# A change to a kernel

A Trainium2 kernel in raw Bass. Each change is traced through the code before it is run; then its result is given, and at the end why.

## The inputs

The reference program's inputs, by name, type and shape:

~~~text
x: float32 [4, 512, 512]
ctx_512: float32 [4, 512, 128]
L0_xattn_Wq: float32 [128, 128]
L0_xattn_Wk: float32 [128, 128]
L0_xattn_gamma_raw: float32 []
L0_ffn_router_w: float32 [8, 512]
L0_ffn_gate_w: float32 [8, 1024, 512]
L0_ffn_up_w: float32 [8, 1024, 512]
L0_ffn_down_w: float32 [8, 512, 1024]
~~~

## The kernel

This version passes the check below. Parts that the changes do not touch are left out, as marked.

~~~python
from contextlib import ExitStack
import concourse.bass as bass
from concourse import mybir
from concourse.alu_op_type import AluOpType as ALU
F32, BF16, I32, I8 = mybir.dt.float32, mybir.dt.bfloat16, mybir.dt.int32, mybir.dt.int8
ACT = mybir.ActivationFunctionType
AX = mybir.AxisListType
P = 128
EPS = 1e-5
MAGIC = 1.5 * 2.0 ** 23
LOWEST = -3.0e38
class Chain:
    def __init__(self, eng, sem):
        self.eng, self.sem, self.n = eng, sem, 0
# ... lines 15 to 17 left out
    def note(self, ins):
        ins.then_inc(self.sem, 1)
        self.n += 1
    def settle(self):
        self.eng.wait_ge(self.sem, self.n)
    def after(self, mark):
        self.eng.wait_ge(self.sem, mark)
# ... lines 25 to 28 left out
def build(nc, x, ctxT, wqT, wkT, gamma, routerT, gateT, upT, downT, out):
    B, N, H = x.shape
    D = wqT.shape[0]
    E = routerT.shape[-1]
    I = gateT.shape[-1]
    RT = N // P
    KH, KI = H // P, I // P
    T = B * N
    TT = T // P
    TOPK = 2
    KEEP = max(1, int(N * 0.3))
    ROUNDS = -(-KEEP // 8)
# ... lines 41 to 47 stand in the diff
    WLEN = KH * I
    NW = E * MATS
# ... lines 50 to 56 stand in the diff
    out_t = out.rearrange("b (t p) h -> (b t) p h", p=P)
    x1_t = x1d[:, :].rearrange("(t p) h -> t p h", p=P)
    weights_dram = tuple(w.rearrange("e p k n -> e p (k n)") for w in (gateT, upT, downT))
    ctx = ExitStack()
    with ctx:
        def sb(name, shape, dt=F32):
            return ctx.enter_context(nc.sbuf_tensor(name, shape, dt))
        def sem(name):
            return ctx.enter_context(nc.semaphore(name))
        bank = [ctx.enter_context(nc.psum_tensor(f"bank{i}", [P, 512], F32)) for i in range(8)]
        w8 = sb("w8", [P, NW, WLEN], I8)
        arena_w = sb("arena_w", [P, 2 * MATS * WLEN], BF16)
# ... lines 69 to 73 left out
        ones_f = sb("ones_f", [P, P])
# ... lines 75 to 81 left out
        abs_part = sb("abs_part", [P, NW])
        wmean = sb("wmean", [P, NW])
        wscale = sb("wscale", [P, NW])
        iota_i = sb("iota_i", [P, E + 1 + TILES], I32)
        iota_e = sb("iota_e", [P, E])
# ... lines 87 to 101 stand in the diff
        small = sb("small", [P, 8, TT])
        m_b = sb("m_b", [P, TT, E], BF16)
        st = sb("st", [P, 2, TT, 6])
# ... lines 105 to 109 left out
        b1 = sb("b1", [P, TT])
        a_ln2 = sb("a_ln2", [P, TT])
        b_ln2 = sb("b_ln2", [P, TT])
        now = sb("now", [P, 2, TT])
# ... lines 114 to 121 left out
        m8 = sb("m8", [P, RT, 8])
# ... lines 123 to 125 left out
        stage = [arena_w[:, 2 * s * WLEN:2 * (s + 1) * WLEN].bitcast(F32) for s in range(STAGES)]
        slot_w = arena_w[:, :]
        used = [0]
        def carve(n):
            o = used[0]
            used[0] += n
            assert used[0] <= ARENA, used[0]
            return arena[:, o:o + n]
        x_all = carve(TT * H).rearrange("p (t h) -> p t h", t=TT)
# ... lines 135 to 137 left out
        k_sb = [carve(N) for _ in range(2)]
        sig = carve(RT * N).rearrange("p (t n) -> p t n", t=RT)
        ctx_sb = [carve(N) for _ in range(2)]
        junk = [sig[:, t, :] for t in range(RT)]
        w_junk = arena[:, qk_at:qk_at + WLEN // 4].bitcast(I8)
        used[0] = scratch
        xq_f = carve(TT * ROW).rearrange("p (t h) -> p t h", t=TT)
        xq = xq_f.bitcast(BF16)
# ... lines 146 to 159 stand in the diff
        xT = carve(H // 2).bitcast(BF16).rearrange("p (k n) -> p k n", k=KH)
        relu_sb = [carve(512) for _ in range(2)]
        sq_sb = [carve(512) for _ in range(2)]
        act_sb = carve(I)
# ... lines 164 to 177 left out
        s_masks = sem("masks_made")
        s_pool_order = sem("pool_order")
        s_dve_order = sem("dve_order")
# ... lines 181 to 183 left out
        s_w_in = [sem(f"weights_in{s}") for s in range(STAGES)]
        s_gamma = sem("gamma_sigmoid")
# ... lines 186 to 189 left out
        s_sim_copied = sem("sim_copied")
        s_stats = sem("batch_statistics")
        s_searched = sem("thresholds_searched")
        s_flags = sem("flags_summed")
        s_slow = sem("slow_order")
# ... lines 195 to 200 stand in the diff
        s_ln2 = sem("ln2_coefs")
        s_h = sem("h_ready")
        s_h_max = sem("h_magnitudes")
        s_h_quant = sem("h_quantised")
        s_hT = sem("h_transposed")
        s_hT_copied = sem("h_transpose_copied")
        s_logits = sem("logits_ready")
# ... lines 208 to 212 left out
        s_scattered = sem("rows_scattered")
        s_abs = sem("abs_sums")
# ... lines 215 to 224 stand in the diff
        s_xr_in = [sem(f"routed_rows_in{s}") for s in range(2)]
        s_xt = sem("routed_transposed")
# ... lines 227 to 238 left out
        s_yb = [sem(f"second_rows_in{s}") for s in range(2)]
        s_x1r = [sem(f"x1_back{s}") for s in range(2)]
# ... lines 241 to 252 stand in the diff
        PAIRS = (LOOP_TO - LOOP_FROM) // 2
        @block.sync
        def _(sp):
            for s in s_y_stored:
                sp.sem_inc(s, 16)
            sp.dma_start(wq_sb[:, :], wqT).then_inc(s_const_in, 16)
# ... lines 259 to 269 stand in the diff
                sp.dma_start(ctx_sb[b % 2], ctxT[b]).then_inc(s_ctx_in[b % 2], 16)
                sp.dma_start(x_all[:, b * RT:(b + 1) * RT, :],
# ... lines 272 to 285 stand in the diff
            def step(i, par, store=True, load=True):
                if load:
                    sp.wait_ge(s_xt_copied, i + 1)
                    load_rows(i + 2, par)
# ... lines 290 to 303 left out
            for t in range(TT):
                if t >= 2:
                    sp.wait_ge(s_sum, t - 1)
                else:
                    for u in range(2):
                        sp.wait_ge(s_y_stored[u], 16 + 16 * ((TILES + 1 - u) // 2))
                sp.dma_start(x1r[t % 2], x1_t[t]).then_inc(s_x1r[t % 2], 16)
                if t >= 1:
                    sp.wait_ge(s_sum, t)
                    sp.dma_start(out_t[t - 1], o_sb[(t - 1) % 2]).then_inc(s_out, 16)
            sp.wait_ge(s_sum, TT)
            sp.dma_start(out_t[TT - 1], o_sb[(TT - 1) % 2]).then_inc(s_out, 16)
            sp.wait_ge(s_out, 16 * TT)
        @block.gpsimd
        def _(pool):
            order = Chain(pool, s_pool_order)
            for m in (ident_f, ident_b):
                order.note(pool.memset(m[:, :], 0.0))
# ... lines 322 to 327 stand in the diff
            order.settle()
            for m in (ident_f, ident_b):
                pool.affine_select(out=m[:, :], in_=m[:, :], compare_op=ALU.not_equal, fill=1.0, base=0,
                                   pattern=[[-1, P]], channel_multiplier=1).then_inc(s_masks, 1)
# ... lines 332 to 341 stand in the diff
                    pool.wait_ge(s_slot_free, e - 1)
                order.settle()
                if e:
                    pool.wait_ge(s_expanded, 16 * e)
# ... lines 346 to 377 stand in the diff
                if t >= 2:
                    pool.wait_ge(s_sum, t - 1)
# ... lines 380 to 396 stand in the diff
                    b = 2 * b2 + u
                    q_bank, k_bank = bank[2 * u], bank[2 * u + 1]
                    pe.wait_ge(s_ctx_in[u], 16 * b2 + 16)
                    nc.tensor.matmul(q_bank[:, :], wq_sb[:, :], ctx_sb[u], start=True, stop=True)
                    nc.tensor.matmul(k_bank[:, :], wk_sb[:, :], ctx_sb[u], start=True, stop=True).then_inc(s_qk, 1)
                    pe.wait_ge(s_qk_copied, 2 * b + 2)
                    for t in range(RT):
                        pe.wait_ge(s_sim_copied, RT * b + t + 1)
                        nc.tensor.matmul(bank[4 + t % 2][:, :], q_sb[u][:, t * P:(t + 1) * P], k_sb[u],
                                         start=True, stop=True).then_inc(s_sim, 1)
# ... lines 407 to 440 stand in the diff
                    u, into = t % 2, bank[2 + t % 2]
                    pe.wait_ge(s_h, RT * b + t + 1)
                    pe.wait_ge(s_hT_copied, RT * b + t + 1)
                    for k in range(KH):
                        last = nc.tensor.transpose(into[:, k * P:(k + 1) * P],
                                                   h_sb[half][:, t, k * P:(k + 1) * P], ident_f[:, :])
                    last.then_inc(s_hT, 1)
                    pe.wait_ge(s_hT_copied, 2 + RT * b + t + 1)
                    for k in range(KH):
                        last = nc.tensor.matmul(logit_bank[:, bass.ds((b * RT + t) * E, E)], hT[u][:, k, :],
                                                router_sb[:, k, :], start=(k == 0), stop=(k == KH - 1))
                    last.then_inc(s_logits, 1)
            pe.wait_ge(s_choice, 1)
            rows = TT * E
# ... lines 455 to 459 left out
                                 start=False, stop=(s == TT - 1))
            for t in range(TT):
# ... lines 462 to 472 stand in the diff
                for k in range(KH):
                    last = nc.tensor.transpose(xT_bank[:, k * P:(k + 1) * P], xr[par][:, k * P:(k + 1) * P],
                                               ident_b[:, :])
                last.then_inc(s_xt, 1)
            def gate_up(i):
                e = expert(i)
                at = (e & 1) * (MATS * WLEN)
                pe.wait_ge(s_expanded, e * 16 + 16)
                pe.wait_ge(s_xt_copied, i + 1)
                for hf in range(2):
                    if not (isinstance(i, int) and i == 0):
                        pe.wait_ge(s_act, 2 * i - 1 + hf)
                    for m in range(2):
                        for k in range(KH):
                            last = nc.tensor.matmul(
# ... lines 488 to 491 left out
            def act_T(i, par):
                pe.wait_ge(s_aq, i + 1)
                pe.wait_ge(s_at_copied, i)
                for k in range(KI):
                    last = nc.tensor.transpose(aT_bank[:, k * P:(k + 1) * P], aq[par][:, k * P:(k + 1) * P],
                                               ident_b[:, :])
                last.then_inc(s_at, 1)
            def down(i, par):
# ... lines 500 to 504 left out
                for k in range(KI):
                    last = nc.tensor.matmul(bank[6 + par][:, :], aT[par][:, k, :],
# ... lines 507 to 530 left out
        def _(act):
            for s in act_starts:
# ... lines 533 to 543 stand in the diff
                act.wait_ge(s_gamma, 1)
                nc.scalar.activation(w8[:, bass.ds(k, 1), :], stage[s], ACT.Copy,
                                     scale=wscale[:, bass.ds(k, 1)]).then_inc(s_w8[s], 1)
            with act.Fori(0, B // 2) as b2:
                for u in range(2):
                    b = 2 * b2 + u
                    act.wait_ge(s_qk, b + 1)
                    nc.scalar.copy(q_sb[u], bank[2 * u][:, :]).then_inc(s_qk_copied, 1)
                    nc.scalar.copy(k_sb[u], bank[2 * u + 1][:, :]).then_inc(s_qk_copied, 1)
                    for t in range(RT):
                        act.wait_ge(s_sim, RT * b + t + 1)
# ... lines 555 to 601 stand in the diff
                    nc.scalar.activation(relu_sb[hf], bank[2 * hf][:, :], ACT.Relu).then_inc(s_act_order, 1)
                    act.wait_ge(s_act_order, 2 * i + hf + 1)
# ... lines 604 to 606 left out
            def copy_T(i, par):
# ... lines 608 to 610 left out
                nc.scalar.copy(aT[par].rearrange("p k n -> p (k n)"), bank[5][:, :].bitcast(BF16)).then_inc(s_at_copied, 1)
            def scale_y(i, par):
                act.wait_ge(s_y, 1 + i + 1)
                act.wait_ge(s_osc, i + 1)
                act.wait_ge(s_y_stored[par], 16 + 8 * (i - par))
# ... lines 616 to 633 left out
        def _(dve):
            V = nc.vector
# ... lines 636 to 647 stand in the diff
            V.tensor_scalar(g_ident[:, :], ident_f[:, :], g_half[:, :], None, ALU.mult).then_inc(s_g_ident, 1)
            chain.note(V.memset(low[:, 1, :], LOW_END[1]))
            chain.note(V.memset(high[:, 1, :], HIGH_END[1]))
# ... lines 651 to 657 stand in the diff
                chain.note(V.tensor_tensor(total, even, odd, ALU.add))
                chain.note(V.tensor_tensor(gap, even, odd, ALU.subtract))
                chain(V.tensor_tensor(squares, st[:, g, :, 2], st[:, g, :, 5], ALU.add))
# ... lines 661 to 664 left out
            def inverse_roots(g):
# ... lines 666 to 671 left out
                chain(V.tensor_scalar(y.bitcast(I32), bits.bitcast(I32), -1.0, float(0x5F3759DF), ALU.mult, ALU.add))
                for r in range(3):
                    chain(V.tensor_tensor(t, y, y, ALU.mult))
# ... lines 675 to 687 stand in the diff
                V.tensor_scalar(row(w8, k), stage[s], wscale[:, bass.ds(k, 1)], 1.0,
                                ALU.mult, ALU.min).then_inc(s_w8[s], 1)
            chain.restart()
            with dve.Fori(0, B // 2) as b2:
                for u in range(2):
                    b = 2 * b2 + u
                    dve.wait_ge(s_x_in[u], 16 * b2 + 16)
# ... lines 695 to 697 left out
                    for t in range(RT):
                        dve.wait_ge(s_sim_copied, 2 + RT * b + t + 1)
# ... lines 700 to 756 left out
            with dve.If(any_bad > 0):
                with dve.Fori(0, TT) as i:
                    tile_bad = dve.value_load(flags_i[0:1, bass.ds(i, 1)], min_val=0, max_val=P)
                    with dve.If(tile_bad > 0):
                        slow(V.tensor_copy(below[0], row(sim, i)))
                        for n in range(ROUNDS):
                            slow(V.max(m8[:, 0, :], below[0]))
                            if n < ROUNDS - 1:
                                slow(V.match_replace(below[0], m8[:, 0, :], below[0], LOWEST))
                        c = (KEEP - 1) % 8
                        slow(V.tensor_copy(now[:, 0, bass.ds(i, 1)], m8[:, 0, c:c + 1]))
# ... lines 768 to 823 stand in the diff
                    b = 2 * b2 + u
                    for t in range(RT):
                        dve.wait_ge(s_h, RT * b + t + 1)
# ... lines 827 to 833 left out
                    marks = []
                    for t in range(RT):
                        dve.wait_ge(s_hT, RT * b + t + 1)
# ... lines 837 to 870 left out
            V.tensor_tensor(m_b[:, :, :], rt[:, 6, :, :], rt[:, 10, :, :], ALU.add).then_inc(s_choice, 1)
            chain(V.tensor_tensor(red[:, 7, :], red[:, 3, :], red[:, 4, :], ALU.add))
            chain(V.reciprocal(red[:, 2, :], red[:, 7, :]))
# ... lines 874 to 885 stand in the diff
            for c in range(TOPK):
# ... lines 887 to 932 stand in the diff
                V.tensor_scalar(fs[par], xr_f[par][:, H // 2:H // 2 + 1], expert_c[:, bass.ds(e, 1)], None,
                                ALU.mult).then_inc(s_dve_order, 1)
                V.tensor_copy(xT.rearrange("p k n -> p (k n)"), bank[4][:, 0:H // 2].bitcast(BF16)).then_inc(s_xt_copied, 1)
            def products(i):
                for hf in range(2):
                    dve.wait_ge(s_sq, 2 * i + hf + 1)
# ... lines 939 to 945 stand in the diff
                chain(V.tensor_scalar(top, top, fs[par], EPS, ALU.mult, ALU.max))
                chain(V.reciprocal(inv, top))
                chain(V.tensor_scalar(k, inv, fs[par], 127.0, ALU.mult, ALU.mult))
# ... lines 949 to 951 left out
                V.tensor_scalar(aq[par], act_r, MAGIC, 127.0, ALU.subtract, ALU.min).then_inc(s_aq, 1)
                if not (isinstance(i, int) and i < 2):
                    dve.wait_ge(s_y_copied, 2 + i - 1)
                V.tensor_scalar(osc[par], top, expert_d[:, bass.ds(e, 1)], None, ALU.mult).then_inc(s_osc, 1)
            def step(i, par, more=True):
# ... lines 957 to 982 left out
def kernel(**inputs):
# ... lines 984 to 990 left out
    E, I, H = gate.shape
# ... lines 992 to 1008 left out
    for name in _INS:
        arr = arrays[name]
        feed[name + "_in"] = arr
        args.append(nc.dram_tensor(name + "_in", arr.shape, mb.dt.from_np(arr.dtype), kind="ExternalInput").ap())
# ... lines 1013 to 1016 left out
~~~

## The check

Each version is built for the chip and then run in the instruction-level simulator with its race detector on. The run must end, and the outputs must be finite and agree with the reference within bounds. A version can fail by a data race, a semaphore race, a deadlock, NaN or inf, wrong values, a read of memory that it has not written, or a refusal by the build. The simulator fills memory that was never written with NaN and refuses most reads of bytes that still belong to an earlier tile.

## Change 1, to the kernel above

~~~diff
--- before.py
+++ after.py
@@ -41,7 +41,6 @@
     LOW_END, HIGH_END = (-0.4, 0.545 * N), (1.1, 0.146 * N)
     COUNTS = 6
     TARGET = KEEP - 4.5
-    REGION = T + P
     TILES = T * TOPK // P + E - 1
     ROW = H // 2 + 1
     MATS = 3
@@ -50,7 +49,7 @@
     STAGES = 3
     ARENA = 13328
     SIM_SCALE = 1.0 / (float((D // 4) ** 0.5) * 4)
-    xs = nc.dram_tensor("routed_rows", [E * REGION, ROW], F32)
+    xs = nc.dram_tensor("routed_rows", [TILES * P, ROW], F32)
     ys = nc.dram_tensor("expert_rows", [TILES * P, H], F32)
     x1d = nc.dram_tensor("x1_rows", [T, H], F32)
     x_t = x.rearrange("b (t p) h -> (b t) p h", p=P)
@@ -87,15 +86,14 @@
         iota_p = sb("iota_p", [P, 1])
         iota_t = sb("iota_t", [P, TILES])
         g_ident = sb("g_ident", [P, P])
-        next_row = sb("next_row", [P, E])
+        first_row = sb("first_row", [P, E])
         slots = sb("slots", [P, TT, TOPK], I32)
-        slots_f = sb("slots_f", [P, 3, TT * TOPK])
-        y_slots = sb("y_slots", [P, TT, TOPK], I32)
         combine = sb("combine", [P, TT, TOPK])
-        pad_slots = sb("pad_slots", [P, E], I32)
-        tab = sb("tab", [P, 4, TILES])
-        tab_i = sb("tab_i", [P, 2, TILES], I32)
-        ends = sb("ends", [P, 4, E])
+        zero_rows = sb("zero_rows", [P, ROW])
+        tab = sb("tab", [P, TILES])
+        past = sb("past", [P, TILES, E - 1])
+        tab_i = sb("tab_i", [P, TILES], I32)
+        ends = sb("ends", [P, 3, E])
         ends_i = sb("ends_i", [P, 2, E], I32)
         expert_c = sb("expert_c", [P, E])
         expert_d = sb("expert_d", [P, E])
@@ -146,14 +144,13 @@
         hT = [carve(H).rearrange("p (k n) -> p k n", k=KH) for _ in range(2)]
         used[0] = 0
         rt = carve(14 * TT * E).rearrange("p (n t e) -> p n t e", n=14, t=TT)
-        zero_rows = carve(ROW)
-        h_sb = [arena_w[:, :].bitcast(F32)[:, (MATS * WLEN) // 2 + u * RT * H:(MATS * WLEN) // 2 + (u + 1) * RT * H]
+        h_sb = [w8[:, NW - 4 + 2 * u:NW - 2 + 2 * u, :].rearrange("p k w -> p (k w)").bitcast(F32)
                 .rearrange("p (t h) -> p t h", t=RT) for u in range(2)]
         SIM_MATS = TT * N * 4 // WLEN
         sim = w8[:, NW - SIM_MATS:NW, :].rearrange("p k w -> p (k w)").bitcast(F32).rearrange(
             "p (t n) -> p t n", t=TT)
-        below = [ctx_sb[0], ctx_sb[1], k_sb[0], k_sb[1]]
-        diag = below[0].rearrange("p (t n) -> p t n", t=RT)
+        below = ctx_sb
+        diag = k_sb[0].rearrange("p (t n) -> p t n", t=RT)
         used[0] = 0
         xr_f = [carve(ROW) for _ in range(2)]
         xr = [v.bitcast(BF16) for v in xr_f]
@@ -195,6 +192,7 @@
         s_sig = sem("sigmoids_ready")
         s_adj = sem("adjacency_ready")
         s_diag = sem("row_scales_ready")
+        s_diag_used = sem("row_scales_used")
         s_x1p = sem("x1_summed")
         s_x1 = sem("x1_ready")
         s_x1_stored = sem("x1_stored")
@@ -215,10 +213,9 @@
         s_wsum = sem("weight_sums")
         s_wscale = sem("weight_scales")
         s_w8 = [sem(f"weights_rounded{s}") for s in range(STAGES)]
+        s_zeroed = sem("routed_rows_zeroed")
         s_tables = sem("tile_tables")
         s_xq_free = sem("quantised_rows_left")
-        s_y_slots = sem("expert_row_places")
-        s_padded = sem("regions_padded")
         s_slot_free = sem("weight_slot_free")
         s_clipped = sem("weights_clipped")
         s_expanded = sem("experts_expanded")
@@ -241,12 +238,18 @@
         s_sum = sem("token_sums")
         s_out = sem("out_stored")
         dve_starts = [s_stats, s_wscale, s_h_quant, s_h_quant]
-        act_starts = [s_abs, s_sim_copied, s_sim_copied, s_x1, s_x1, s_hT_copied,
+        act_starts = [s_abs, s_sim_copied, s_sim_copied] + RT * [s_x1] + [s_hT_copied,
                       s_hT_copied, s_y_copied, s_y_copied]
         pe_starts = [s_wsum, s_logits, s_logits, s_y]
         W_SEARCH, W_ADJ = STAGES, STAGES + STAGES * (COUNTS // 2)
-        assert W_ADJ + STAGES * B == NW
-        POOL_CLIPS = [k for k in range(NW) if k < W_ADJ or k % STAGES == 0]
+        W_REST = W_ADJ + 2 * B
+        assert W_REST == NW - 4
+        passing = [(k, k % STAGES) for k in range(W_ADJ)] + [(W_ADJ, 0), (W_ADJ + 1, 1), (W_REST, 2)] + \
+                  [(k, (k - W_ADJ) % 2) for k in range(W_ADJ + 2, W_REST)] + \
+                  [(W_REST + 1, 0), (W_REST + 2, 1), (W_REST + 3, 2)]
+        ADJ_TURN = W_ADJ // STAGES
+        LAST_TURN = [sum(1 for _k, s in passing if s == u) for u in range(STAGES)]
+        POOL_CLIPS = list(range(W_ADJ)) + list(range(W_ADJ, W_REST, 2))
         block = ctx.enter_context(nc.Block())
         LOOP_FROM, LOOP_TO = 2, TILES - 1
         assert (LOOP_TO - LOOP_FROM) % 2 == 0
@@ -259,11 +262,13 @@
             sp.dma_start(wk_sb[:, :], wkT).then_inc(s_const_in, 16)
             sp.dma_start(router_sb[:, :, :], routerT).then_inc(s_const_in, 16)
             sp.dma_start(g_raw[:, :], gamma.to_broadcast([P, 1])).then_inc(s_const_in, 16)
-            def load_weights(k):
+            def load_weights(n):
+                k, s = passing[n]
                 e, m = divmod(k, MATS)
-                if k >= STAGES:
-                    sp.wait_ge(s_w8[k % STAGES], k // STAGES)
-                sp.dma_start(stage[k % STAGES], weights_dram[m][e]).then_inc(s_w_in[k % STAGES], 16)
+                turn = sum(1 for _k, u in passing[:n] if u == s)
+                if turn:
+                    sp.wait_ge(s_w8[s], turn)
+                sp.dma_start(stage[s], weights_dram[m][e]).then_inc(s_w_in[s], 16)
             for b in range(B):
                 if b >= 2:
                     sp.wait_ge(s_stats, 1 + b - 1)
@@ -272,14 +277,16 @@
                              x_t[b * RT:(b + 1) * RT].rearrange("t p h -> p t h")).then_inc(s_x_in[b % 2], 16)
                 if 1 <= b <= STAGES:
                     load_weights(b - 1)
-            for k in range(STAGES, NW):
-                load_weights(k)
+                if b == 1:
+                    sp.wait_ge(s_masks, 9)
+                    sp.dma_start(xs[:, :].rearrange("(t p) r -> p t r", p=P),
+                                 zero_rows[:, :].unsqueeze(1).to_broadcast([P, TILES, ROW])).then_inc(s_zeroed, 16)
+            for n in range(STAGES, NW):
+                load_weights(n)
             sp.wait_ge(s_tables, 1)
             sp.wait_ge(s_scattered, 16 * TT * TOPK)
-            sp.wait_ge(s_padded, 16 * E)
             def load_rows(i, par):
-                row = sp.value_load(tab_i[0:1, 1, bass.ds(i, 1)], min_val=0, max_val=E * REGION - P)
-                sp.dma_start(xr_f[par], xs[bass.ds(row, P), :]).then_inc(s_xr_in[par], 16)
+                sp.dma_start(xr_f[par], xs[bass.ds(i * P, P), :]).then_inc(s_xr_in[par], 16)
             def store_rows(i, par):
                 sp.wait_ge(s_y_copied, 2 + i + 1)
                 sp.dma_start(ys[bass.ds(i * P, P), :], y_sb[par]).then_inc(s_y_stored[par], 16)
@@ -322,6 +329,7 @@
             order.note(pool.memset(tri_b[:, :], 1.0))
             pool.memset(ones_b[:, :], 1.0).then_inc(s_masks, 1)
             pool.memset(ones_f[:, :], 1.0).then_inc(s_masks, 1)
+            pool.memset(zero_rows[:, :], 0.0).then_inc(s_masks, 1)
             pool.iota(iota_i[:, 0:E], pattern=[[1, E]], base=0, channel_multiplier=0).then_inc(s_masks, 1)
             pool.iota(iota_i[:, E:E + 1], pattern=[[1, 1]], base=0, channel_multiplier=1).then_inc(s_masks, 1)
             pool.iota(iota_i[:, E + 1:E + 1 + TILES], pattern=[[1, TILES]], base=0, channel_multiplier=0).then_inc(s_masks, 1)
@@ -332,10 +340,13 @@
             pool.affine_select(out=tri_b[:, :], in_=tri_b[:, :], compare_op=ALU.is_gt, fill=0.0, base=0,
                                pattern=[[1, P]], channel_multiplier=-1).then_inc(s_masks, 1)
             def clip(k):
-                pool.wait_ge(s_w8[k % STAGES], k // STAGES + 1)
+                n, s = next((n, s) for n, (m, s) in enumerate(passing) if m == k)
+                pool.wait_ge(s_w8[s], 1 + sum(1 for _k, u in passing[:n] if u == s))
                 order.note(pool.tensor_scalar(w8[:, k, :], w8[:, k, :], 1.0, -1.0, ALU.min, ALU.max))
             def expand(e):
                 if e >= 2:
+                    if e == 2:
+                        pool.wait_ge(s_tables, 1)
                     end = pool.value_load(ends_i[0:1, 0, e - 2:e - 1], min_val=0, max_val=TILES)
                     pool.wait_ge(s_y, 1 + end)
                     pool.sem_inc(s_slot_free, 1)
@@ -346,32 +357,23 @@
                 o = (e % 2) * MATS * WLEN
                 pool.dma_start(slot_w[:, o:o + MATS * WLEN].rearrange("p (m w) -> p m w", m=MATS),
                                w8[:, e * MATS:(e + 1) * MATS, :]).then_inc(s_expanded, 16)
-            EARLY = 11
-            for k in POOL_CLIPS[:EARLY]:
+            for k in POOL_CLIPS:
                 clip(k)
-            pool.wait_ge(s_clipped, B)
-            expand(0)
             pool.wait_ge(s_slots, 1)
-            order.note(pool.memset(zero_rows, 0.0))
-            order.settle()
+            pool.wait_ge(s_zeroed, 16)
             for t in range(TT):
                 for c in range(TOPK):
                     pool.indirect_dma_start(
                         xs[:, :], bass.IndirectOffsetOnAxis(ap=slots[:, t, c:c + 1], axis=0),
                         xq_f[:, t, :], None).then_inc(s_scattered, 16)
-            pool.wait_ge(s_tables, 1)
-            for e in range(E):
-                pool.indirect_dma_start(
-                    xs[:, :], bass.IndirectOffsetOnAxis(ap=pad_slots[:, e:e + 1], axis=0),
-                    zero_rows, None).then_inc(s_padded, 16)
-            late = list(POOL_CLIPS[EARLY:])
+                if t == TT // 2:
+                    for u in range(2):
+                        pool.wait_ge(s_w8[u], LAST_TURN[u])
+                    expand(0)
+            pool.wait_ge(s_w8[2], LAST_TURN[2])
+            pool.wait_ge(s_clipped, B + 1)
             for e in range(1, E):
-                while late and late[0] < (e + 1) * MATS:
-                    clip(late.pop(0))
                 expand(e)
-                if late:
-                    clip(late.pop(0))
-            pool.wait_ge(s_y_slots, 1)
             for u in range(2):
                 pool.wait_ge(s_y_stored[u], 16 + 16 * ((TILES + 1 - u) // 2))
             for t in range(TT):
@@ -380,17 +382,17 @@
                 for c, (buf, sm) in enumerate(((ya, s_ya), (yb, s_yb))):
                     pool.indirect_dma_start(
                         buf[t % 2], None, ys[:, :],
-                        bass.IndirectOffsetOnAxis(ap=y_slots[:, t, c:c + 1], axis=0)).then_inc(sm[t % 2], 16)
+                        bass.IndirectOffsetOnAxis(ap=slots[:, t, c:c + 1], axis=0)).then_inc(sm[t % 2], 16)
         @block.tensor
         def _(pe):
             for s in pe_starts:
                 pe.sem_inc(s, 1)
             pe.wait_ge(s_const_in, 64)
-            pe.wait_ge(s_masks, 8)
+            pe.wait_ge(s_masks, 9)
             logit_bank, rank_bank = bank[0], bank[1]
-            def weight_sum(k):
-                pe.wait_ge(s_abs, 1 + k + 1)
-                nc.tensor.matmul(bank[7][:, 0:1], ones_f[:, :], abs_part[:, bass.ds(k, 1)],
+            def weight_sum(k, sums, col=0):
+                pe.wait_ge(s_abs, 1 + sums)
+                nc.tensor.matmul(bank[7][:, col:col + 1], ones_f[:, :], abs_part[:, bass.ds(k, 1)],
                                  start=True, stop=True).then_inc(s_wsum, 1)
             with pe.Fori(0, B // 2) as b2:
                 for u in range(2):
@@ -407,34 +409,38 @@
             for k in range(STAGES):
                 if k:
                     pe.wait_ge(s_wscale, 1 + k)
-                weight_sum(k)
+                weight_sum(k, k + 1)
             with pe.Fori(0, COUNTS // 2) as j:
                 for m in range(STAGES):
                     pe.wait_ge(s_wscale, 1 + W_SEARCH + STAGES * j + m)
-                    weight_sum(W_SEARCH + STAGES * j + m)
+                    weight_sum(W_SEARCH + STAGES * j + m, W_SEARCH + STAGES * j + m + 1)
             pe.wait_ge(s_searched, 1)
             nc.tensor.matmul(bank[6][:, 0:TT], ones_f[:, :], bad[:, :], start=True, stop=True).then_inc(s_flags, 1)
             pe.wait_ge(s_g_ident, 1)
-            with pe.Fori(0, B) as b:
+            def x1_sums(b, first=False):
+                pe.wait_ge(s_wscale, 1 + W_ADJ + 2 * b)
                 for m in range(2):
-                    pe.wait_ge(s_wscale, 1 + W_ADJ + STAGES * b + m)
-                    weight_sum(W_ADJ + STAGES * b + m)
+                    weight_sum(W_ADJ + 2 * b + m, W_ADJ + 2 * b + m + (1 if first else 2), m)
                 pe.wait_ge(s_diag, b + 1)
+                for i in range(RT):
+                    pe.wait_ge(s_x1, RT * b + i + 1)
+                    last = nc.tensor.matmul(bank[2 + i][:, :], diag[:, i, :], x_all[:, bass.ds(b * RT + i, 1), :],
+                                            start=True, stop=False)
+                last.then_inc(s_diag_used, 1)
                 pe.wait_ge(s_adj, RT * b + RT)
                 for i in range(RT):
-                    into = bank[4 + i % 2]
-                    pe.wait_ge(s_x1, RT * b + i + 1)
-                    nc.tensor.matmul(into[:, :], diag[:, i, :], x_all[:, bass.ds(b * RT + i, 1), :],
-                                     start=True, stop=False)
-                    nc.tensor.matmul(into[:, :], g_ident[:, :], sig[:, i, :],
-                                     start=False, stop=False)
+                    into = bank[2 + i]
+                    nc.tensor.matmul(into[:, :], g_ident[:, :], sig[:, i, :], start=False, stop=False)
                     for j in range(RT):
-                        last = nc.tensor.matmul(into[:, j * P:(j + 1) * P],
-                                                sig[:, j, i * P:(i + 1) * P],
+                        last = nc.tensor.matmul(into[:, j * P:(j + 1) * P], sig[:, j, i * P:(i + 1) * P],
                                                 g_ident[:, :], start=False, stop=(j == RT - 1))
                     last.then_inc(s_x1p, 1)
-                pe.wait_ge(s_wscale, 1 + W_ADJ + STAGES * b + 2)
-                weight_sum(W_ADJ + STAGES * b + 2)
+            x1_sums(0, first=True)
+            with pe.Fori(1, B) as b:
+                x1_sums(b)
+            pe.wait_ge(s_wscale, 1 + W_REST)
+            for m in range(3):
+                weight_sum(W_REST + m, W_REST + m + 1, m)
             with pe.Fori(0, B // 2) as b2:
                 for b_t in range(2 * RT):
                     b, t, half = 2 * b2 + b_t // RT, b_t % RT, b_t // RT
@@ -462,11 +468,12 @@
                 last = nc.tensor.matmul(rank_bank[:, rows:rows + E], ones_b[:, :], m_b[:, t, :],
                                         start=(t == 0), stop=(t == TT - 1))
             last.then_inc(s_rank, 1)
+            weight_sum(NW - 1, NW)
             xT_bank = bank[4][:, 0:H // 2].bitcast(BF16)
             aT_bank = bank[5][:, :].bitcast(BF16)
             pe.wait_ge(s_tables, 1)
             def expert(i):
-                return pe.value_load(tab_i[0:1, 0, bass.ds(i, 1)], min_val=0, max_val=E - 1)
+                return pe.value_load(tab_i[0:1, bass.ds(i, 1)], min_val=0, max_val=E - 1)
             def rows_T(i, par):
                 pe.wait_ge(s_xr_in[par], 16 * (i // 2) + 16 if isinstance(i, int) else i * 8 + 16 - 8 * par)
                 pe.wait_ge(s_xt_copied, i)
@@ -533,11 +540,11 @@
                 act.sem_inc(s, 1)
             act.wait_ge(s_const_in, 64)
             nc.scalar.activation(g_sig[:, :], g_raw[:, :], ACT.Sigmoid).then_inc(s_gamma, 1)
-            def magnitude(k, s, turn):
+            def magnitude(k, s, turn, sums=None, into=w_junk):
                 act.wait_ge(s_w_in[s], 16 * turn + 16)
-                act.wait_ge(s_abs, k + 1)
+                act.wait_ge(s_abs, k + 1 if sums is None else sums)
                 act.wait_ge(s_gamma, 1)
-                nc.scalar.activation(w_junk, stage[s], ACT.Abs,
+                nc.scalar.activation(into, stage[s], ACT.Abs,
                                      accum_out=abs_part[:, bass.ds(k, 1)]).then_inc(s_abs, 1)
             def rounded(k, s):
                 act.wait_ge(s_wscale, 1 + k + 1)
@@ -555,47 +562,62 @@
                         act.wait_ge(s_gamma, 1)
                         nc.scalar.mul(sim[:, bass.ds(RT * b + t, 1), :], bank[4 + t % 2][:, :],
                                       SIM_SCALE).then_inc(s_sim_copied, 1)
-            def three(k, turn, rounds, between=lambda: None):
+            def three(k, turn):
                 magnitude(k, 0, turn)
                 magnitude(k + 1, 1, turn)
                 rounded(k, 0)
                 magnitude(k + 2, 2, turn)
-                between()
-                if rounds > 1:
-                    rounded(k + 1, 1)
-            three(0, 0, 2)
+                rounded(k + 1, 1)
+            three(0, 0)
             with act.Fori(0, COUNTS // 2) as j:
-                three(W_SEARCH + STAGES * j, 1 + j, 2)
-            with act.Fori(0, B) as b:
-                act.wait_ge(s_searched, 2)
+                three(W_SEARCH + STAGES * j, 1 + j)
+            act.wait_ge(s_searched, 2)
+            def x1_out(b):
+                for t in range(RT):
+                    act.wait_ge(s_x1p, RT * b + t + 1)
+                    act.wait_ge(s_gamma, 1)
+                    nc.scalar.activation(x_all[:, bass.ds(RT * b + t, 1), :], bank[2 + t][:, :], ACT.Identity,
+                                         bias=b1[:, bass.ds(RT * b + t, 1)]).then_inc(s_x1, 1)
+                act.wait_ge(s_x1, RT + RT * b + RT)
+                act.dma_start(x1d[bass.ds(b * N, N), :].rearrange("(t p) h -> p t h", p=P),
+                              x_all[:, bass.ds(RT * b, RT), :]).then_inc(s_x1_stored, 16)
+            def batch(b, first=False):
+                k = W_ADJ + 2 * b
+                for m in range(2):
+                    magnitude(k + m, m, ADJ_TURN + b, k + m + 1 if first else k + m + 2)
+                if not first:
+                    x1_out(b - 1)
                 for t in range(RT):
                     nc.scalar.activation(sig[:, t, :], sim[:, bass.ds(RT * b + t, 1), :], ACT.Sigmoid).then_inc(s_sig, 1)
-                def x1_out():
-                    for t in range(RT):
-                        act.wait_ge(s_x1p, RT * b + t + 1)
-                        act.wait_ge(s_gamma, 1)
-                        nc.scalar.activation(x_all[:, bass.ds(RT * b + t, 1), :], bank[4 + t % 2][:, :], ACT.Identity,
-                                             bias=b1[:, bass.ds(RT * b + t, 1)]).then_inc(s_x1, 1)
-                    act.wait_ge(s_x1, 2 + RT * b + RT)
-                    act.dma_start(x1d[bass.ds(b * N, N), :].rearrange("(t p) h -> p t h", p=P),
-                                  x_all[:, bass.ds(RT * b, RT), :]).then_inc(s_x1_stored, 16)
-                three(W_ADJ + STAGES * b, 1 + COUNTS // 2 + b, 1, between=x1_out)
+                if first:
+                    magnitude(W_REST, 2, ADJ_TURN, k + 3)
+                rounded(k, 0)
+            batch(0, first=True)
+            with act.Fori(1, B) as b:
+                batch(b)
+            x1_out(B - 1)
+            for m in (1, 2):
+                magnitude(W_REST + m, m - 1, ADJ_TURN + B)
             act.wait_ge(s_ln2, 1)
             with act.Fori(0, B // 2) as b2:
-              for u in range(2):
-                b = 2 * b2 + u
-                act.wait_ge(s_h_quant, b + 1)
-                act.wait_ge(s_gamma, 1)
-                for t in range(RT):
-                    at = bass.ds(RT * b + t, 1)
-                    nc.scalar.activation(h_sb[u][:, t, :], x_all[:, at, :], ACT.Identity, bias=b_ln2[:, at],
-                                         scale=a_ln2[:, at]).then_inc(s_h, 1)
-                for t in range(RT):
-                    act.wait_ge(s_hT, RT * b + t + 1)
-                    act.wait_ge(s_logits, RT * b + t + 1)
-                    nc.scalar.copy(hT[t % 2].rearrange("p k n -> p (k n)"), bank[2 + t % 2][:, :]).then_inc(s_hT_copied, 1)
+                for u in range(2):
+                    b = 2 * b2 + u
+                    act.wait_ge(s_h_quant, b + 1)
+                    act.wait_ge(s_gamma, 1)
+                    for t in range(RT):
+                        at = bass.ds(RT * b + t, 1)
+                        nc.scalar.activation(h_sb[u][:, t, :], x_all[:, at, :], ACT.Identity, bias=b_ln2[:, at],
+                                             scale=a_ln2[:, at]).then_inc(s_h, 1)
+                    for t in range(RT):
+                        act.wait_ge(s_hT, RT * b + t + 1)
+                        act.wait_ge(s_logits, RT * b + t + 1)
+                        nc.scalar.copy(hT[t % 2].rearrange("p k n -> p (k n)"), bank[2 + t % 2][:, :]).then_inc(s_hT_copied, 1)
             act.wait_ge(s_rmax, 1)
             nc.scalar.activation(rt[:, 2, :, :], rt[:, 1, :, :], ACT.Exp).then_inc(s_exp, 1)
+            for m, s in ((1, 0), (2, 1), (0, 2)):
+                rounded(W_REST + m, s)
+            magnitude(NW - 1, 2, LAST_TURN[2] - 1, into=w8[:, NW - 1, :])
+            rounded(NW - 1, 2)
             def squares(i):
                 for hf in range(2):
                     act.wait_ge(s_gu, 2 * i + hf + 1)
@@ -636,12 +658,11 @@
             chain = Chain(dve, s_dve_order)
             for s in dve_starts:
                 dve.sem_inc(s, 1)
-            dve.wait_ge(s_masks, 8)
+            dve.wait_ge(s_masks, 9)
             chain.note(V.tensor_copy(iota_e[:, :], iota_i[:, 0:E]))
             chain.note(V.tensor_copy(iota_p[:, :], iota_i[:, E:E + 1]))
             chain.note(V.tensor_copy(iota_t[:, :], iota_i[:, E + 1:E + 1 + TILES]))
             chain.settle()
-            chain.note(V.tensor_scalar(next_row[:, :], iota_e[:, :], float(REGION), None, ALU.mult))
             dve.wait_ge(s_gamma, 1)
             chain.note(V.tensor_scalar(g_half[:, :], g_sig[:, :], 0.5, None, ALU.mult))
             chain(V.tensor_scalar(g_rest[:, :], g_sig[:, :], -1.0, 1.0, ALU.mult, ALU.add))
@@ -651,7 +672,7 @@
             def row(tiles, i):
                 return tiles[:, bass.ds(i, 1), :].rearrange("p a n -> p (a n)")
             def apart():
-                dve.wait_ge(s_masks, 8)
+                dve.wait_ge(s_masks, 9)
             def mean_var(g):
                 even, odd = st[:, g, :, 1], st[:, g, :, 4]
                 total, gap, squares, gap2 = (nw[:, n, g, :] for n in range(4))
@@ -675,13 +696,13 @@
                     chain(V.tensor_tensor(t, t, v, ALU.mult))
                     chain(V.tensor_scalar(t, t, -0.5, 1.5, ALU.mult, ALU.add))
                     chain(V.tensor_tensor(rstd[:, g, :] if r == 2 else y, y, t, ALU.mult))
-            def weight_scale(k):
+            def weight_scale(k, column=0):
                 col = bass.ds(k, 1)
                 dve.wait_ge(s_wsum, 1 + k + 1)
                 apart()
-                chain(V.tensor_scalar(wmean[:, col], bank[7][:, 0:1], 1.0 / (P * WLEN), EPS, ALU.mult, ALU.max))
-                ins = V.reciprocal(wscale[:, col], wmean[:, col])
-                ins.then_inc(s_wscale, 1)
+                chain(V.tensor_scalar(wmean[:, col], bank[7][:, column:column + 1], 1.0 / (P * WLEN), EPS,
+                                      ALU.mult, ALU.max))
+                V.reciprocal(wscale[:, col], wmean[:, col]).then_inc(s_wscale, 1)
             def rounded(k, s):
                 dve.wait_ge(s_wscale, 1 + k + 1)
                 apart()
@@ -768,56 +789,68 @@
                         slow(V.tensor_scalar(place[:, bass.ds(i, 1)], m8[:, 0, c:c + 1], 0.0, None, ALU.mult))
                         slow.restart()
             V.engine_nop().then_inc(s_searched, 1)
-            with dve.Fori(0, B) as b:
-                marks = []
+            def clip(k):
+                chain(V.tensor_scalar(row(w8, k), row(w8, k), 1.0, -1.0, ALU.min, ALU.max))
+            def x1_stats(b):
                 for t in range(RT):
-                    chain.note(V.tensor_scalar(below[t], row(sim, RT * b + t), now[:, 0, bass.ds(RT * b + t, 1)], LOWEST,
-                                               ALU.is_gt, ALU.mult))
-                    marks.append(chain.n)
-                for t in range(RT):
-                    chain.after(marks[t])
-                    chain.note(V.tensor_tensor(below[t], below[t], row(sim, RT * b + t), ALU.add))
-                    marks[t] = chain.n
-                for t in range(RT):
-                    chain.after(marks[t])
-                    chain.note(V.max(m8[:, t, :], below[t]))
+                    dve.wait_ge(s_x1, RT + RT * b + t + 1)
+                    apart()
+                    chain.note(V.bn_stats(row(st[:, 0], RT * b + t), row(x_all, RT * b + t)))
+            def batch(b, first=False):
                 chain.note(V.tensor_tensor(pick[:, 0], iota_e[:, :].unsqueeze(1).to_broadcast([P, RT, 8]),
                                            place[:, bass.ds(RT * b, RT)].unsqueeze(2).to_broadcast([P, RT, 8]),
                                            ALU.is_equal))
-                chain.settle()
+                for half in range(2):
+                    marks = []
+                    for t in (2 * half, 2 * half + 1):
+                        chain.note(V.tensor_scalar(below[t % 2], row(sim, RT * b + t),
+                                                   now[:, 0, bass.ds(RT * b + t, 1)], LOWEST, ALU.is_gt, ALU.mult))
+                        marks.append(chain.n)
+                    for t in (2 * half, 2 * half + 1):
+                        chain.after(marks[t % 2])
+                        chain.note(V.tensor_tensor(below[t % 2], below[t % 2], row(sim, RT * b + t), ALU.add))
+                        marks[t % 2] = chain.n
+                    for t in (2 * half, 2 * half + 1):
+                        chain.after(marks[t % 2])
+                        chain.note(V.max(m8[:, t, :], below[t % 2]))
+                    chain.settle()
                 chain.note(V.tensor_tensor(pick[:, 1], pick[:, 0], m8[:, :, :], ALU.mult))
+                if not first:
+                    dve.wait_ge(s_diag_used, b)
+                    apart()
                 for t in range(RT):
                     chain.note(V.tensor_scalar(diag[:, t, :], ident_f[:, :], a1[:, bass.ds(RT * b + t, 1)], None, ALU.mult))
                 chain.settle()
+                V.engine_nop().then_inc(s_diag, 1)
                 chain(V.tensor_reduce(thr[:, :], pick[:, 1], AX.X, ALU.add))
-                V.engine_nop().then_inc(s_diag, 1)
                 for t in range(RT):
                     dve.wait_ge(s_sig, RT * b + t + 1)
                     apart()
                     V.scalar_tensor_tensor(sig[:, t, :], row(sim, RT * b + t), thr[:, t:t + 1], sig[:, t, :],
                                            ALU.is_ge, ALU.mult).then_inc(s_adj, 1)
-                k = W_ADJ + STAGES * b
-                weight_scale(k)
-                weight_scale(k + 1)
-                dve.wait_ge(s_x1p, RT * b + RT)
+                k = W_ADJ + 2 * b
+                weight_scale(k, 0)
+                weight_scale(k + 1, 1)
                 rounded(k + 1, 1)
-                for t in range(RT):
-                    dve.wait_ge(s_x1, 2 + RT * b + t + 1)
-                    apart()
-                    chain.note(V.bn_stats(row(st[:, 0], RT * b + t), row(x_all, RT * b + t)))
-                weight_scale(k + 2)
-                rounded(k + 2, 2)
-                for m in (1, 2):
-                    dve.wait_ge(s_w8[m], 1 + COUNTS // 2 + b + 1)
-                    apart()
-                    chain(V.tensor_scalar(row(w8, k + m), row(w8, k + m), -1.0, None, ALU.max))
+                if not first:
+                    x1_stats(b - 1)
+                dve.wait_ge(s_w8[1], ADJ_TURN + b + 1)
+                apart()
+                clip(k + 1)
                 V.engine_nop().then_inc(s_clipped, 1)
                 chain.restart()
+            batch(0, first=True)
+            with dve.Fori(1, B) as b:
+                batch(b)
+            x1_stats(B - 1)
+            chain.settle()
             mean_var(slice(0, 1))
             inverse_roots(slice(0, 1))
             chain.note(V.tensor_copy(a_ln2[:, :], rstd[:, 0, :]))
             chain(V.scalar_tensor_tensor(b_ln2[:, :], mean[:, 0, :], -1.0, rstd[:, 0, :], ALU.mult, ALU.mult))
             V.engine_nop().then_inc(s_ln2, 1)
+            for m in range(3):
+                weight_scale(W_REST + m, m)
             chain.restart()
             with dve.Fori(0, B // 2) as b2:
                 for u in range(2):
@@ -874,12 +907,26 @@
             for c in range(TOPK):
                 chain.note(V.tensor_tensor(combine[:, :, c], red[:, 3 + c, :], red[:, 2, :], ALU.mult))
             dve.wait_ge(s_rank, 1)
-            chain.note(V.tensor_tensor(rt[:, 11, :, :], bank[1][:, 0:TT * E].rearrange("p (t e) -> p t e", e=E),
-                                       next_row[:, :].unsqueeze(1).to_broadcast([P, TT, E]), ALU.add))
+            rows, tiles, end = bank[1][:, TT * E:TT * E + E], ends[:, 0, :], ends[:, 2, :]
+            chain(V.tensor_scalar(ends_i[:, 1, :], rows, float(P - 1), None, ALU.add))
+            chain(V.tensor_scalar(ends_i[:, 0, :], ends_i[:, 1, :], 7, None, ALU.arith_shift_right))
+            chain(V.tensor_copy(tiles, ends_i[:, 0, :]))
+            chain.note(V.tensor_copy(ends[:, 1, :], tiles))
+            chain.note(V.tensor_copy(ends[:, 2, :], tiles))
             chain.settle()
+            src, dst = 1, 2
+            for step in (1, 2, 4):
+                chain.note(V.tensor_copy(ends[:, dst, 0:step], ends[:, src, 0:step]))
+                chain(V.tensor_tensor(ends[:, dst, step:E], ends[:, src, step:E], ends[:, src, 0:E - step], ALU.add))
+                src, dst = dst, src
+            end = ends[:, src, :]
+            chain(V.tensor_tensor(first_row[:, :], end, tiles, ALU.subtract))
+            chain(V.tensor_scalar(first_row[:, :], first_row[:, :], float(P), None, ALU.mult))
+            chain(V.tensor_tensor(rt[:, 11, :, :], bank[1][:, 0:TT * E].rearrange("p (t e) -> p t e", e=E),
+                                  first_row[:, :].unsqueeze(1).to_broadcast([P, TT, E]), ALU.add))
             for c in range(TOPK):
                 chain.note(V.tensor_tensor(rt[:, 12 + c, :, :], rt[:, 11, :, :], rt[:, 6 + 4 * c, :, :], ALU.mult))
-            chain(V.tensor_tensor(next_row[:, :], bank[1][:, TT * E:TT * E + E], next_row[:, :], ALU.add))
+            chain.settle()
             for c in range(TOPK):
                 chain.note(V.tensor_reduce(red[:, c, :], rt[:, 12 + c, :, :], AX.X, ALU.add))
             chain.settle()
@@ -887,46 +934,24 @@
                 chain.note(V.tensor_copy(slots[:, :, c], red[:, c, :]))
             chain.settle()
             V.engine_nop().then_inc(s_slots, 1)
-            rows, tiles, end = ends[:, 0, :], ends[:, 1, :], ends[:, 2, :]
-            chain(V.tensor_scalar(ends[:, 3, :], iota_e[:, :], -float(REGION), None, ALU.mult))
-            chain(V.tensor_tensor(rows, next_row[:, :], ends[:, 3, :], ALU.add))
-            chain(V.tensor_scalar(ends_i[:, 1, :], rows, float(P - 1), None, ALU.add))
-            chain(V.tensor_scalar(ends_i[:, 0, :], ends_i[:, 1, :], 7, None, ALU.arith_shift_right))
-            chain(V.tensor_copy(tiles, ends_i[:, 0, :]))
-            chain(V.tensor_copy(end[:, 0:1], tiles[:, 0:1]))
-            for e in range(1, E):
-                chain(V.tensor_tensor(end[:, e:e + 1], end[:, e - 1:e], tiles[:, e:e + 1], ALU.add))
-            chain(V.tensor_copy(ends_i[:, 0, :], end))
-            chain(V.tensor_scalar(small[:, 0, 0:1], end[:, E - 1:E], -1.0, None, ALU.add))
-            chain(V.tensor_scalar(tab[:, 0, :], iota_t[:, :], small[:, 0, 0:1], None, ALU.min))
-            chain(V.memset(tab[:, 1, :], 0.0))
-            chain(V.tensor_scalar(tab[:, 2, :], tab[:, 0, :], float(P), None, ALU.mult))
-            chain(V.tensor_scalar(ends[:, 3, :], tiles, -float(P), float(REGION), ALU.mult, ALU.add))
-            for e in range(E - 1):
-                chain(V.tensor_scalar(tab[:, 3, :], tab[:, 0, :], end[:, e:e + 1], None, ALU.is_ge))
-                chain(V.tensor_tensor(tab[:, 1, :], tab[:, 1, :], tab[:, 3, :], ALU.add))
-                chain(V.scalar_tensor_tensor(tab[:, 2, :], tab[:, 3, :], ends[:, 3, e:e + 1], tab[:, 2, :],
-                                             ALU.mult, ALU.add))
-            chain(V.tensor_copy(tab_i[:, 0, :], tab[:, 1, :]))
-            chain(V.tensor_copy(tab_i[:, 1, :], tab[:, 2, :]))
-            chain(V.tensor_scalar(ends[:, 3, :], next_row[:, :], iota_p[:, :], None, ALU.add))
-            chain(V.tensor_copy(pad_slots[:, :], ends[:, 3, :]))
+            chain.note(V.tensor_copy(ends_i[:, 0, :], end))
+            chain(V.tensor_tensor(past[:, :, :], iota_t[:, :].unsqueeze(2).to_broadcast([P, TILES, E - 1]),
+                                  end[:, 0:E - 1].unsqueeze(1).to_broadcast([P, TILES, E - 1]), ALU.is_ge))
+            chain(V.tensor_reduce(tab[:, :], past[:, :, :], AX.X, ALU.add))
+            chain(V.tensor_copy(tab_i[:, :], tab[:, :]))
             V.engine_nop().then_inc(s_tables, 1)
-            row_f, past, less = slots_f[:, 0, :], slots_f[:, 1, :], slots_f[:, 2, :]
-            chain(V.tensor_copy(row_f, slots[:, :, :].rearrange("p t c -> p (t c)")))
-            chain(V.tensor_scalar(ends[:, 3, :], tiles, float(P), -float(REGION), ALU.mult, ALU.add))
-            chain(V.tensor_copy(less, row_f))
-            for e in range(E - 1):
-                chain(V.tensor_scalar(past, row_f, float((e + 1) * REGION), None, ALU.is_ge))
-                chain(V.scalar_tensor_tensor(less, past, ends[:, 3, e:e + 1], less, ALU.mult, ALU.add))
-            V.tensor_copy(y_slots[:, :, :].rearrange("p t c -> p (t c)"), less).then_inc(s_y_slots, 1)
+            weight_scale(NW - 1)
+            for k, s in ((W_REST + 1, 0), (W_REST + 2, 1), (W_REST, 2), (NW - 1, 2)):
+                dve.wait_ge(s_w8[s], LAST_TURN[s] - (1 if k == W_REST else 0))
+                clip(k)
+            V.engine_nop().then_inc(s_clipped, 1)
             dve.wait_ge(s_wscale, 1 + NW)
             wm = wmean[:, :].rearrange("p (e m) -> p m e", m=MATS)
             chain(V.tensor_tensor(expert_c[:, :], wm[:, 0, :], wm[:, 0, :], ALU.mult))
             chain(V.tensor_tensor(expert_c[:, :], expert_c[:, :], wm[:, 1, :], ALU.mult))
             chain(V.tensor_scalar(expert_d[:, :], wm[:, 2, :], 1.0 / 127.0, None, ALU.mult))
             def rows_in(i, par):
-                e = dve.value_load(tab_i[0:1, 0, bass.ds(i, 1)], min_val=0, max_val=E - 1)
+                e = dve.value_load(tab_i[0:1, bass.ds(i, 1)], min_val=0, max_val=E - 1)
                 dve.wait_ge(s_xt, i + 1)
                 if not (isinstance(i, int) and i == 0):
                     dve.wait_ge(s_gu, 2 * i)
@@ -939,7 +964,7 @@
                     V.tensor_tensor(act_sb[:, hf * 512:(hf + 1) * 512], bank[2 * hf + 1][:, :], sq_sb[hf],
                                     ALU.mult).then_inc(s_act, 1)
             def quantise(i, par):
-                e = dve.value_load(tab_i[0:1, 0, bass.ds(i, 1)], min_val=0, max_val=E - 1)
+                e = dve.value_load(tab_i[0:1, bass.ds(i, 1)], min_val=0, max_val=E - 1)
                 top, inv, k = tiny[:, 0:1], tiny[:, 1:2], tiny[:, 2:3]
                 dve.wait_ge(s_act, 2 * i + 2)
                 chain(V.tensor_reduce(top, act_sb, AX.X, ALU.max, apply_absolute_value=True))
~~~

### Trace

**Step 1: the hunks in order.**
- `REGION` goes. `xs` becomes `[TILES*P, ROW]`, sharing `ys`'s row numbering.
- Tables change: `first_row`, `zero_rows`, `past`, smaller `tab`, `tab_i` and `ends`. `y_slots` and `pad_slots` go.
- `h_sb` moves to `w8[20:24]`, `below` to the two `ctx_sb`, `diag` to `k_sb[0]`.
- New semaphores are `s_diag_used` and `s_zeroed`. `s_x1` starts at 4. `passing`, `ADJ_TURN` and `LAST_TURN` appear.
- SP: loads follow `passing`, `xs` is zero-filled, rows load at `i*P`.
- Pool: nine masks, all clips first, scatter, `expand(0)` at `t == 8`.
- PE: `weight_sum` gains a column of bank 7. x1 uses banks 2 to 5.
- ACT: x1 output is delayed one batch; four last weights are rounded after Exp.
- DVE: two `below` buffers, later statistics, scanned ends, late clips.

**Step 2: sizes and turns.** The printed shapes give H = N = 512, RT = 4, I = 1024, WLEN = 4096, E = 8 and NW = 24. `W_ADJ` is 12, and the old assertion gives B = 4. Hence `W_REST` = 20, TT = 16, TILES = 39. `passing` holds 12+3+6+3 = 24 entries. Stages 0, 1 and 2 have 9, 9 and 6 turns. Load (20,2) needs `s_w8[2]` at 4, (21,0) needs 8, (23,2) needs 5, each met by an earlier rounding.

**Step 3: do the `s_abs` counts still match?** It starts at 1. Magnitude 12 waits for 13, 13 for 14, and 20 for `k + 3` = 15. In batch 1, magnitude 14 waits for 16, which is 1+15. After batch 3 there are 21 sums, so magnitude 21 waits for exactly 22. Magnitude 23 waits for 24. PE's sum 14 waits for 17 and sum 20 for 22. `weight_sum` and `weight_scale` both run in order of k, so the counts close.

**Step 4: x1 pipeline.** For b=0, PE's `s_x1` waits of 1 to 4 are met by the starts. For b=1, wait 5 needs the evacuation of bank 2 by `x1_out(0)`; b=3 needs 13 to 16. ACT batch 1 waits `s_x1p` 1 to 4 before overwriting `sig`. DVE waits `s_diag_used >= b` before rewriting `diag`. PE batch 1 needs `s_wscale >= 15`, which DVE gives at weight 13 in batch 0. No cycle appears.

**Step 5: `below` and `pick`.** Tiles 0 and 1, then 2 and 3 use the two buffers. `chain.settle()` ends each half before reuse. `diag` is settled before the nop raises `s_diag`.

**Step 6: does `w8` lose live bytes?** `sim` fills slots 16 to 23, two per batch. Batch 2 rounds 16 and 17, the space of sim batch 0; `s_x1p` already implies the `s_adj` reads. `h_sb` holds 2*4096 bytes = 2048 floats = RT*H per half, written after `s_ln2`. ACT overwrites slots 20 to 23 only after `s_rmax`, with PE's reads covered by `s_hT`. DVE's own h reads stand in omitted lines.

**Step 7: expansion.** Slot 0 is arena_w 0 to 12287, over stage 0 and half of stage 1; `expand(0)` waits both at 9. Slot 1 waits `s_w8[2]` at 6 and `s_clipped` at 5. Rounding 23 waits for `weight_scale(NW - 1)`, whose PE sum comes before PE's table wait. `expand(2)` waits `s_tables` before its value load. These close.

**Step 8: routing.** The scan with steps 1, 2, 4 leaves the inclusive sum in `ends[:,2]`. `tiles` stays in row 0. At most 32+7 = 39 tiles arise, so slots stay below 4992. A tile past the end gets expert 7 and zero rows; `fs` is 0 and EPS guards the reciprocal. Pool waits `s_zeroed` 16 before scattering, and `zero_rows` is written before `s_masks` reaches 9 (3 memsets, 3 iotas, 3 selects). The PSUM read for `ends_i` is DVE's only tensor input there.

**Step 9: space.** `past` adds 1092 bytes and `zero_rows` 1028, while removals return about 1200. Growth is under 1 KiB, with the other sums omitted.

**Step 10: bank 7.** Previously every sum was preceded by a wait for the preceding scale: `pe.wait_ge(s_wscale, 1 + W_ADJ + STAGES * b + m)`. Now one wait precedes two sums: `weight_sum(W_ADJ + 2 * b + m, ..., m)`. For b=0, sum 12 writes column 0 and raises `s_wsum` to 14. Sum 13 writes column 1 once `s_abs` is 15. DVE runs `weight_scale(12, 0)`, waits `s_wsum >= 14`, and reads `bank[7][:, 0:1]`. Is DVE behind sum 13? Its earlier waits on `s_sig` prove that magnitude 13 finished on ACT, since ACT's sigmoids follow it. They do not prove PE's matmul finished. PE's next link with DVE is `s_diag`, raised by DVE, so it does not hold the read back.

**Step 11: the same at the tail.** After `s_wscale >= 21`, PE writes columns 0, 1 and 2 for weights 20, 21 and 22, held only by `s_abs`. DVE reads column 0 at `s_wsum >= 22` while sum 21 or 22 may be writing. The bytes differ, but the bank and all quadrants match. The Trainium skill's PSUM page says a TensorE write and a VectorE access to one bank and quadrant at once collide even at disjoint columns, and that guards belong to the bank. On likely timing the sigmoids separate the first pair, so values would come out right; the missing order remains.

**Step 12: weighing.** Counts, storage reuse and tables close on the printed lines. The one fault followed to an end is the unordered bank 7 pair, first met in batch 0. The check counts a bank conflict among data races; whether it treats disjoint columns so is the doubt. The forecast is a data race, with a pass as the near alternative.

Verdict before the run: it fails with a data race (chance of passing: 47 in 100).

### Result

The version failed with a data race.

~~~text
PsumBankConflict: PSUM bank conflict (core 0): DVE READ(bank7) and the earlier PE WRITE(bank7) both use PSUM bank 7, partitions 0-31, and nothing orders them: the earlier instruction is PE instruction #39 and engine DVE is only synchronized with PE instructions through #38.
Prior Instruction I-754 :  PE Matmult wait:S[abs_sums]>=15 out=[dt.float32@bank7_set+1:[[512, 128], [1, 1]]] in=[dt.float32@abs_part_set+13:[[24, 128], [1, 1]], dt.float32@ones_f_set:[[128, 128], [1, 128]]] start_tensor_calc=True stop_tensor_calc=True tile_size=(128, 128) tile_position=(0, 0)  update:S[weight_sums]++1
Current Instruction I-3682 : DVE TensorScalarPtr wait:S[masks_made]>=9 out=[dt.float32@wmean_set+12:[[24, 128], [1, 1]]] in=[dt.float32@bank7_set:[[512, 128], [1, 1]], 0.0000019073486328125, 0.00001] op0=AluOpType.mult reverse0=False op1=AluOpType.max reverse1=False apply_transpose=False is_tensor_scalar_addr=False is_scalar_tensor_tensor=False is_tensor_tensor_scan=False negate_second_output=False  update:S[dve_order]++1
~~~

## Trying a fix

Step 10 found this, and step 11 its tail twin. PE #39, waiting `abs_sums>=15`, is sum 13; DVE's read into `wmean` column 12 is `weight_scale(12, 0)`, which covers PE only through #38, sum 12. The first scale of each group must await the whole group.

~~~diff
--- before.py
+++ after.py
@@ -697,7 +697,7 @@
                     chain(V.tensor_scalar(t, t, -0.5, 1.5, ALU.mult, ALU.add))
                     chain(V.tensor_tensor(rstd[:, g, :] if r == 2 else y, y, t, ALU.mult))
-            def weight_scale(k, column=0):
+            def weight_scale(k, column=0, later=0):
                 col = bass.ds(k, 1)
-                dve.wait_ge(s_wsum, 1 + k + 1)
+                dve.wait_ge(s_wsum, 1 + k + 1 + later)
                 apart()
                 chain(V.tensor_scalar(wmean[:, col], bank[7][:, column:column + 1], 1.0 / (P * WLEN), EPS,
@@ -830,5 +830,5 @@
                                            ALU.is_ge, ALU.mult).then_inc(s_adj, 1)
                 k = W_ADJ + 2 * b
-                weight_scale(k, 0)
+                weight_scale(k, 0, 1)
                 weight_scale(k + 1, 1)
                 rounded(k + 1, 1)
@@ -851,5 +851,5 @@
             V.engine_nop().then_inc(s_ln2, 1)
             for m in range(3):
-                weight_scale(W_REST + m, m)
+                weight_scale(W_REST + m, m, 2 - m)
             chain.restart()
             with dve.Fori(0, B // 2) as b2:
~~~

Batch 0 now reads at `s_wsum >= 15`, the tail at 24, so no group's matmul is outstanding. PE's existing `s_wscale` waits keep the next group behind the reads. Later sums need only magnitudes that ACT issues without the group's scales, so no cycle appears. No storage is added. The left-out lines and a second fault hidden behind this first report remain the main risk; a pass is more likely. Chance of passing: 77 in 100.

The patched version passed the check.

The run confirms that waiting for the whole group ends the conflict and that no second fault stops the check; the patched version was not run on a chip. No run tested the tail hunk alone. The patch cures the fault and gives up only the unsafe overlap of a group's reads with its later sums. A PE wait on `s_wscale` before each sum would also do, but would undo the batching. The forecast's "PE's existing `s_wscale` waits" does not hold for `weight_sum(NW - 1, NW)`: it is ordered through `s_abs`, since ACT rounds weights 20 to 22 first.

## Why change 1 failed

Between two engines, columns do not separate accesses in PSUM; bank and quadrant do, by the message and the Trainium skill's PSUM page. Before the change, a `s_wscale` wait ahead of each sum after sum 0 held its write until the preceding scale had read the bank. By that page, an overlapping TensorE write and VectorE read raise a hardware error, and the reader can get wrong data, in a smaller share for a small footprint; here the read is one column. A run on a chip is exposed to this whenever the two overlap; how often they would was not measured.

The trace in hindsight. The forecast was right, at close odds, and step 10 decided it: the message names exactly its pair. Only its "every sum" is too wide by one: sum 0 had no such wait, and no preceding scale. The result settles step 12's doubt: the checker does count disjoint columns of one bank as a conflict. Step 11's tail fault is real by the same rule but not named by the message; the patched version removes it with a wait for 24. Step 6 left DVE's reads of `h_sb`, and step 9 the space total, to omitted lines; the patched version's pass shows no fault in either.

To carry over. When a per-matmul handshake is batched so that several matmuls write different columns of one PSUM bank, check that each read by another engine is ordered, one way or the other, against each of those matmuls that shares its bank and quadrant. Letting the first reader wait for the last matmul is one way; letting a matmul wait for the read is another. Disjoint columns give no protection between two engines within a bank and quadrant.
